# A change to a kernel

A Trainium2 kernel in raw Bass. Each change is traced through the code before it is run; then its result is given, and at the end why.

## The inputs

From the reference program:

~~~python
kernel_name = 'mk_xattn_ffn_d1_seqx_r8_d59c8d'
~~~

The reference program's inputs, by name, type and shape:

~~~text
x: float32 [64, 64, 256]
ctx_1024: float32 [64, 64, 128]
fside_BxSx2_0: float32 [64, 64, 2]
L0_xattn_Wq: float32 [256, 256]
L0_xattn_Wkv: float32 [128, 512]
L0_xattn_Wout: float32 [256, 256]
L0_xattn_bout: float32 [256]
L0_ffn_Wg: float32 [8, 256]
L0_ffn_W1: float32 [8, 176, 256]
L0_ffn_W2: float32 [8, 176, 256]
L0_ffn_W3: float32 [8, 256, 176]
~~~

## The kernel

This version passes the check below. Parts that the changes do not touch are left out, as marked.

~~~python
import math
from contextlib import ExitStack
import numpy as np
import concourse.bass as bass
from concourse import mybir
P = 128
ALU = mybir.AluOpType
ACT = mybir.ActivationFunctionType
F32 = mybir.dt.float32
FR = mybir.dt.float32r
BF16 = mybir.dt.bfloat16
I32 = mybir.dt.int32
U32 = mybir.dt.uint32
AX_X = mybir.AxisListType.X
MAGIC = 1.5 * 2.0 ** 23
EPS = 1e-5
class Turn:
    def __init__(self, i, c, u=2):
        self.i, self.c, self.u = i, c, u
    def plus(self, d):
        return Turn(self.i, self.c + d, self.u)
    def times(self, m, d=0):
        return self.i * (self.u * m) + (self.c * m + d)
    @property
    def n(self):
        return self.times(1)
    def slot(self, ring):
        return self.c % ring
    def round(self, ring):
        return self.i * (self.u // ring) + self.c // ring
    @property
    def par(self):
        return self.slot(2)
    @property
    def half(self):
        return self.round(2)
    def n_from(self, first):
        return not isinstance(self.i, int) or self.n >= first
    def within(self, end):
        return not isinstance(self.i, int) or 0 <= self.n < end
def xattn_ffn_kernel(nc, x, ctx_in, pos, Wq, Wkv, Wout, bout, Wg, W1, W2, W3, out):
    B, N, D = x.shape
    CD = ctx_in.shape[2]
    E, H, _ = W1.shape
    TOKENS = B * N
    T = TOKENS // P
    KC = D // P
# ... lines 48 to 51 left out
    TR = 4
    SCALE = float(np.float32(1.0) / np.sqrt(np.float32(HD)))
    H2 = 64
    HP = P + H2
    RC = TOKENS + P
    NBLK = 2 * TOKENS // P + E - 1
    SPARE = E - 1
# ... lines 59 to 64 stand in the diff
    out_rows = out.rearrange("b n d -> (b n) d")
    pos_rows = pos.rearrange("b n c -> (b n) c").rearrange("(t p) c -> p t c", p=P)
    routed = nc.dram_tensor("routed_rows", (E * RC + SPARE * P, RW), F32, kind="Internal").ap()
    results = nc.dram_tensor("result_rows", (2 * TOKENS, D), F32, kind="Internal").ap()
    with ExitStack() as es:
        def sb(name, shape, dt=F32):
            return es.enter_context(nc.sbuf_tensor(name, shape, dt))
        def sem(name):
            return es.enter_context(nc.semaphore(name))
        ps_s = es.enter_context(nc.psum_tensor("logit_banks", [P, RG * 512], F32))
        ps_qkv = es.enter_context(nc.psum_tensor("qkv_banks", [P, 1024], F32))
        ps_nd = es.enter_context(nc.psum_tensor("bank6", [P, 512], F32))
        ps_tr = es.enter_context(nc.psum_tensor("bank7", [P, 512], F32))
        banks = [ps_s[:, n * 512:(n + 1) * 512] for n in range(RG)] + [ps_qkv[:, 0:512], ps_qkv[:, 512:1024],
# ... lines 79 to 84 stand in the diff
        x_sb = sb("x_sb", [P, 2, D])
        ctx_sb = sb("ctx_sb", [P, 2, CD])
# ... lines 87 to 96 left out
        negmax = sb("negmax", [P, 2, HEADS])
        mT = sb("mT", [HEADS, 2, P])
# ... lines 99 to 105 stand in the diff
        top8 = sb("top8", [P, T, 8])
        idx8 = sb("idx8", [P, 8], U32)
        onehot = sb("onehot", [P, 2, E])
        chosen = sb("chosen", [P, E], BF16)
        seen = sb("seen", [P, E], BF16)
        place = sb("place", [P, E])
        place2 = sb("place2", [P, 2, E])
        slots = sb("slots", [P, TR, 2], I32)
        ident = sb("ident", [P, P])
        tri = sb("tri", [P, P], BF16)
        ones_bf = sb("ones_bf", [P, P], BF16)
        mask32 = sb("mask32", [P, 32])
        mask = sb("mask", [P, GH])
# ... lines 119 to 126 stand in the diff
        iota_ei = sb("iota_ei", [P, E], I32)
        region = sb("region", [P, E])
# ... lines 129 to 136 stand in the diff
        wout_sb = sb("wout_sb", [P, KC, D + E])
        wg_raw = sb("wg_raw", [E, D])
        wg_sum = sb("wg_sum", [E, 1])
# ... lines 140 to 174 stand in the diff
            late = early("late", [P, 6144])
            mid = early("mid", [P, 4096])
            xT = early("xT", [P, TR, 3 * P])
        pT = late[:, 0:2048]
        vst = late[:, 2048:4096].rearrange("p (t v c) -> p t v c", t=2, c=32)
        qm = late[:, 4096:6144].rearrange("p (t c b h k) -> p t c b h k", t=2, c=KC, b=2, h=GH)
# ... lines 181 to 184 left out
        ms = mid[:, 2048:3072]
        rope_b, rot = mid[:, 3072:3584], mid[:, 3584:4096]
        w12_lo = sb("w12_lo", [P, E, KC, 2 * H], FR)
        w3_lo = sb("w3_lo", [P, E, D], FR)
        x_hi = sb("x_hi", [P, 2, D], FR)
# ... lines 190 to 195 stand in the diff
        w_in = sem("w_in")
        wf1_in = sem("wf1_in")
        wf2_in = sem("wf2_in")
# ... lines 199 to 202 left out
        dve_const = sem("dve_const")
        dve_step = sem("dve_step")
        rope_tables = sem("rope_tables")
        wt_done = sem("wt_done")
# ... lines 207 to 215 left out
        s_done, max_done, mT_done, mT_sb, ms_in, st_done, exp_done, pv_done = (
            sem(s) for s in ("s_done", "max_done", "mT_done", "mT_sb", "ms_in", "st_done", "exp_done", "pv_done"))
# ... lines 218 to 223 left out
        top_done, rank_done, rank_read, slot_done = (
            sem(s) for s in ("top_done", "rank_done", "rank_read", "slot_done"))
        route_step = sem("route_step")
# ... lines 227 to 234 stand in the diff
            sem(s) for s in ("bT_done", "bT_sb", "h_done", "silu_done", "gated_done", "hT_done", "hT_sb",
                             "y_done", "y_copied"))
        y_out = [sem(f"y_out{n}") for n in range(RB)]
        dest_done = sem("dest_done")
        wdiff_done, wexp_done, wtop_done = sem("wdiff_done"), sem("wexp_done"), sem("wtop_done")
        wg_done, wg_sb = sem("wg_done"), sem("wg_sb")
# ... lines 241 to 247 stand in the diff
        NWB = NWT - 10
        wt_banks = [banks[0], banks[1], banks[2], banks[3]]
# ... lines 250 to 257 stand in the diff
                return 1, n // KC, n % KC
            if n < E * KC + E:
# ... lines 260 to 262 left out
        def weight_copy(n):
            kind, e, c = weight_bank(n)
            ps = wt_banks[n % 4]
            if kind == 3:
                rest = w3_hi[H2:P, e, 1, :]
                return (w3_hi[:, e].rearrange("p c d -> p (c d)"), ps[:, 0:2 * D],
                        [(w3_lo[:, e], ps[:, 0:D], w3_hi[:, e, 0, :]), (rest, ps[H2:P, D:2 * D], rest)])
            first = 0 if kind == 1 else H
# ... lines 271 to 282 left out
        def apart(eng):
            eng.sem_inc(waits_over, 1)
        def wait_past(eng, semaphore, value):
            if not (isinstance(value, int) and value <= 0):
                eng.wait_ge(semaphore, value)
        def pipeline(body):
            def do(stage, t, *args):
                if t.within(T):
                    stage(t, *args)
            for c in range(-6, T + 4):
                body(do, Turn(0, c, TR))
        def blocks(eng, body, after, prepare=None):
            def do(stage, b):
                if b.within(NBLK):
                    stage(b)
            for c in range(NBLK + after):
# ... lines 299 to 311 stand in the diff
            do_banks(range(NWA + 4, NWB))
            stage(Turn(0, 0, RB))
            do_banks(range(NWB, NWB + 4))
            stage(Turn(0, 1, RB))
# ... lines 316 to 321 left out
        def _(sp):
            def load_tile(t):
                wait_past(sp, xb_done, t.n - 1)
                wait_past(sp, xT_done, t.n - 1)
                sp.dma_start(x_sb[:, t.par, :], x_rows[bass.ds(t.times(P), P), :]).then_inc(in_tile[t.par], 16)
                sp.dma_start(ctx_sb[:, t.par, :], ctx_rows[bass.ds(t.times(P), P), :]).then_inc(in_tile[t.par], 16)
            load_tile(Turn(0, 0, TR))
            sp.dma_start(wg_raw[:], Wg).then_inc(wg_in, 16)
            sp.dma_start(wq_raw[:], Wq.rearrange("(c p) n -> p c n", p=P)).then_inc(wqk_in, 16)
            sp.dma_start(wkv_raw[:], Wkv).then_inc(wqk_in, 16)
            sp.dma_start(pos_sb[:], pos_rows).then_inc(pos_in, 16)
            load_tile(Turn(0, 1, TR))
            sp.dma_start(bout_sb[:], bout.rearrange("(a n) -> a n", a=1).broadcast_to([P, D])).then_inc(w_in, 16)
            sp.dma_start(wout_sb[:, :, 0:D], Wout.rearrange("(c p) n -> p c n", p=P)).then_inc(w_in, 16)
            def load_ffn(c):
# ... lines 337 to 349 stand in the diff
            def send_max(t):
                sp.wait_ge(mT_sb, t.n + 1)
                wait_past(sp, st_done, t.times(2))
                for r in range(RG):
                    sp.dma_start(ms[32 * r:32 * r + 1, :].rearrange("a (g n) -> a g n", n=P),
                                 mT[8 * r:8 * r + 8, t.par, :]).then_inc(ms_in, 16)
            def body(do, t):
# ... lines 357 to 359 left out
                if t.c == 2:
# ... lines 361 to 376 stand in the diff
                wait_past(sp, dest_done, b.n - RB + 1)
# ... lines 378 to 399 stand in the diff
            nc.gpsimd.memset(ident[:], 0.0).then_inc(pool_step, 1)
            nc.gpsimd.memset(mask32[:], 1.0).then_inc(pool_step, 1)
            nc.gpsimd.memset(tri[:], 1.0).then_inc(pool_step, 1)
            nc.gpsimd.memset(pad_row[:], 0.0).then_inc(pool_step, 1)
            pool.wait_ge(pool_step, 4)
            nc.gpsimd.affine_select(out=ident[:], in_=ident[:], compare_op=ALU.not_equal, fill=1.0, base=0,
# ... lines 406 to 413 left out
            nc.gpsimd.iota(dest_i[:], [[P, T], [TOKENS, 2]], base=0, channel_multiplier=1).then_inc(pool_const, 1)
            nc.gpsimd.iota(iota_ei[:], [[1, E]], base=0, channel_multiplier=0).then_inc(pool_const, 1)
            nc.gpsimd.iota(jrow_i[:], [[1, NBLK]], base=0, channel_multiplier=0).then_inc(pool_const, 1)
            nc.gpsimd.memset(pad_row[:, D:RW], float(NOWHERE)).then_inc(pool_const, 1)
# ... lines 418 to 469 left out
            def body(do, t):
# ... lines 471 to 497 left out
        def _(dve):
# ... lines 499 to 506 left out
            def rope(t):
# ... lines 508 to 517 left out
                for i in range(2):
# ... lines 519 to 521 left out
                    for x in range(2):
                        ins = V.tensor_tensor(
# ... lines 524 to 569 left out
            def mark_choices(t):
                dve.wait_ge(route_step, t.times(4, 2))
                V.tensor_tensor(onehot[:], iota_e[:].unsqueeze(1).broadcast_to([P, 2, E]),
                                idx8[:, 0:2].unsqueeze(2).broadcast_to([P, 2, E]), ALU.is_equal).then_inc(route_step, 1)
            def join_choices(t):
                dve.wait_ge(route_step, t.times(4, 3))
                wait_past(dve, rank_done, t.n)
                V.tensor_tensor(chosen[:], onehot[:, 0, :], onehot[:, 1, :], ALU.add).then_inc(top_done, 1)
# ... lines 578 to 583 stand in the diff
                dve.wait_ge(rank_read, t.n + 1)
                V.tensor_tensor(place2[:], onehot[:], place[:].unsqueeze(1).broadcast_to([P, 2, E]), ALU.mult)\
                    .then_inc(route_step, 1)
            def set_slots(t):
                dve.wait_ge(route_step, t.times(4, 4))
                wait_past(dve, scattered[t.slot(TR)], t.round(TR) * 32)
                with nc.allow_low_precision(reason="sums of one row number and zeros"):
                    V.tensor_reduce(slots[:, t.slot(TR), :], place2[:], AX_X, ALU.add).then_inc(slot_done, 1)
            steps = [0]
            def step(ins):
# ... lines 594 to 596 left out
            V.memset(ones_row[:], 1.0).then_inc(dve_const, 1)
            V.memset(vst, 0.0).then_inc(dve_const, 1)
# ... lines 599 to 605 stand in the diff
                for h in range(2):
                    ins = V.memset(ones_pair[64 * h:64 * h + 64, par, 16 * h + 8 * par:16 * h + 8 * par + 8], 1.0)
            ins.then_inc(dve_const, 1)
            dve.wait_ge(pool_const, N_POOL_CONST)
            V.tensor_reduce(mask[:], mask32[:].rearrange("p (a h) -> p h a", h=GH), AX_X, ALU.add)\
                .then_inc(dve_const, 1)
            step(V.tensor_copy(iota_e[:], iota_ei[:]))
            V.tensor_scalar(region[:], iota_e[:], float(RC), None, ALU.mult).then_inc(dve_const, 1)
            V.tensor_copy(jrow[:], jrow_i[:]).then_inc(dve_const, 1)
            V.tensor_copy(dest[:], dest_i[:]).then_inc(dve_const, 1)
            def prepare():
# ... lines 617 to 619 left out
                V.tensor_scalar(wg_c[:], wg_raw[:], wg_mean[:, 0:1], None, ALU.add).then_inc(wg_centred, 1)
# ... lines 621 to 648 left out
            def split_weights(which):
                for n in which:
# ... lines 651 to 653 left out
                    for lo, ps, hi in weight_copy(n)[2]:
                        ins = V.tensor_tensor(lo, ps, hi.bitcast(F32), ALU.subtract)
                    ins.then_inc(wt_sb, 1)
            def body(do, t):
# ... lines 658 to 677 left out
                if is_first(t, 5):
# ... lines 679 to 708 stand in the diff
                dve.wait_ge(silu_done, b.n + 1)
                wait_past(dve, hT_done, b.n - 1)
                V.tensor_tensor(gated[:, b.par, 0:H], act_h[:, b.par, :], ps_h[b.par][:, H:2 * H], ALU.mult)
                V.tensor_tensor(gated[:, b.par, HP:HP + H - P], act_h[:, b.par, P:H], ps_h[b.par][:, H + P:2 * H],
                                ALU.mult).then_inc(gated_done, 1)
            def split_hT(b):
                dve.wait_ge(hT_hi, b.n + 1)
                V.tensor_tensor(h_lo[:, b.par].rearrange("p c t -> p (c t)"), ps_hT[b.par][:, 0:2 * P],
                                h_hi[:, b.par].rearrange("p c t -> p (c t)").bitcast(F32), ALU.subtract).then_inc(hT_sb, 1)
# ... lines 718 to 727 stand in the diff
            dve.wait_ge(wtop_done, 1)
            V.reciprocal(wtop[:, 0, :], wsum[:]).then_inc(wtop_done, 1)
# ... lines 730 to 754 stand in the diff
            def copy_xT(t):
                act.wait_ge(xT_done, t.n + 1)
                wait_past(act, v_done, t.n - TR + 1)
                S.activation(xT[:, t.slot(TR)], ps_tr[:, 0:3 * P], ACT.Copy).then_inc(xT_sb, 1)
            def copy_v(t):
                act.wait_ge(v_done, t.n + 1)
                wait_past(act, pv_done, t.times(2, -2))
                for c in range(2):
                    into = vst[64 * c:64 * c + 64, t.par].rearrange("p (j q) c -> p j q c", q=2)
# ... lines 764 to 801 left out
            def copy_weights(which):
                for n in which:
                    act.wait_ge(wt_done, n + 1)
                    hi, ps, _ = weight_copy(n)
# ... lines 806 to 826 left out
            def body(do, t):
# ... lines 828 to 842 left out
                    sines()
# ... lines 844 to 850 stand in the diff
                S.activation(x_hi[:, b.par, :], ps_tr[:, 0:D], ACT.Copy).then_inc(bT_hi, 1)
            def copy_hT(b):
                act.wait_ge(hT_done, b.n + 1)
                wait_past(act, y_done, b.n - 1)
                S.activation(h_hi[:, b.par].rearrange("p c t -> p (c t)"), ps_hT[b.par][:, 0:2 * P], ACT.Copy)\
                    .then_inc(hT_hi, 1)
            def copy_y(b):
                act.wait_ge(y_done, b.n + 1)
                wait_past(act, y_out[b.slot(RB)], b.round(RB) * 16)
                S.activation(y_sb[:, b.slot(RB), :], ps_y[b.par][:, 0:D], ACT.Copy).then_inc(y_copied, 1)
            def silu(b):
                act.wait_ge(h_done, b.n + 1)
                wait_past(act, gated_done, b.n - 1)
                S.activation(act_h[:, b.par, :], ps_h[b.par][:, 0:H], ACT.Silu).then_inc(silu_done, 1)
# ... lines 865 to 869 left out
            last_weights(copy_weights, copy_xbT)
# ... lines 871 to 883 stand in the diff
            def transpose_x(t):
                pe.wait_ge(xn_done, t.n + 1)
                pe.wait_ge(in_tile[t.par], t.half * 32 + 32)
# ... lines 887 to 890 left out
                M.transpose(ps_tr[:, D:D + P], ctx_sb[:, t.par, :], ident[:]).then_inc(xT_done, 1)
# ... lines 892 to 922 left out
            def logits(t):
                pe.wait_ge(km_done, t.times(KC, KC))
                wait_past(pe, exp_done, t.times(2, -2))
                for b in range(2):
                    for c in range(KC):
                        for r in range(RG):
                            rows = slice(32 * r, 32 * r + 32)
# ... lines 930 to 937 left out
            def shifted_logits(t):
                pe.wait_ge(qm_done, t.n + 1)
                pe.wait_ge(max_done, upto2(t.times(2, 4)))
                for b in range(2):
                    for c in range(KC):
                        for r in range(RG):
                            rows = slice(32 * r, 32 * r + 32)
# ... lines 945 to 957 left out
            def attend(t, c):
# ... lines 959 to 977 left out
                ins.then_inc(pv_done, 1)
            def project_out(t):
                pe.wait_ge(norm_done, t.n + 1)
                for c in range(KC):
                    ins = M.matmul(ps_nd[:, 0:D + E], attnT[:, c * P:(c + 1) * P], wout_sb[:, c, :],
                                   start=(c == 0), stop=(c == KC - 1))
                ins.then_inc(out_done, 1)
            def rank(t):
                pe.wait_ge(top_done, t.n + 1)
                wait_past(pe, chosen_done, t.n)
# ... lines 988 to 993 stand in the diff
                transpose_weights(banks_of(t, slot))
            def transpose_weights(which):
                for n in which:
                    kind, e, c = weight_bank(n)
                    if n == 0:
                        pe.wait_ge(exp_done, 2 * T)
                        pe.wait_ge(wf1_in, 32)
                    if n == E * KC:
# ... lines 1002 to 1007 stand in the diff
                    if kind == 3:
                        for d in range(KC):
# ... lines 1010 to 1017 stand in the diff
                pe.wait_ge(wg_centred, 1)
                for c in range(KC):
                    ins = M.transpose(ps_nd[:, c * E:(c + 1) * E], wg_c[:, c * P:(c + 1) * P], ident[0:E, 0:E])
                ins.then_inc(wg_done, 1)
            def make_gate_weights():
                pe.wait_ge(wg_sb, 1)
                pe.wait_ge(w_in, 16 * N_W)
# ... lines 1025 to 1043 left out
            def body(do, t):
# ... lines 1045 to 1067 left out
            pe.wait_ge(chosen_done, T)
            pe.wait_ge(x1_done, T)
            M.matmul(ps_k[:, 0:E], ones_bf[:], seen[:], start=True, stop=True).then_inc(cnt_done, 1)
            def transpose_block(b):
                pe.wait_ge(blk_in[b.slot(RB)], b.round(RB) * 16 + 16)
                wait_past(pe, bT_sb, b.n)
                for c in range(KC):
                    ins = M.transpose(ps_tr[:, c * P:(c + 1) * P], xb[:, b.slot(RB), c * P:(c + 1) * P], ident[:])
                ins.then_inc(bT_done, 1)
            ahead = [pe.alloc_register(f"expert{n}") for n in range(RB + 2)]
# ... lines 1078 to 1083 stand in the diff
            def expert_of(b):
                return experts[b.c - first_known[0]]
# ... lines 1086 to 1095 left out
            def transpose_hidden(b):
# ... lines 1097 to 1099 left out
                M.transpose(ps_hT[b.par][:, P:2 * P], gated[:, b.par, P:HP + H2], ident[:]).then_inc(hT_done, 1)
            def result(b):
# ... lines 1102 to 1104 left out
                main, rest = w3_hi[:, bass.ds(e, 1), 0, :], w3_hi[:, bass.ds(e, 1), 1, :]
                parts = [(h_hi, 0, main), (h_hi, 0, w3_lo[:, bass.ds(e, 1), :]), (h_hi, 1, rest),
                         (h_lo, 0, main), (h_lo, 1, rest)]
                for n, (h, c, w) in enumerate(parts):
                    ins = M.matmul(ps_y[b.par][:, 0:D], h[:, b.par, c, :], w.rearrange("p a d -> p (a d)"),
# ... lines 1110 to 1116 stand in the diff
            def ffn_body(do, b):
                do(hidden, b)
# ... lines 1119 to 1140 left out
~~~

## The check

Each version is built for the chip and then run in the instruction-level simulator with its race detector on. The run must end, and the outputs must be finite and agree with the reference within bounds. A version can fail by a data race, a semaphore race, a deadlock, NaN or inf, wrong values, a read of memory that it has not written, or a refusal by the build. The simulator fills memory that was never written with NaN and refuses most reads of bytes that still belong to an earlier tile.

## Change 1, to the kernel above

~~~diff
--- before.py
+++ after.py
@@ -59,6 +59,11 @@
     NPAIR = T + 6
     RW = D + 1
     NOWHERE = 1 << 20
+    T1 = 20
+    FULL = 2 * T1 - E + 1
+    EARLY = 2 * T1 + E - 1
+    REST = NBLK - FULL
+    UNITS = T // 2
     assert N == 64 and P == 2 * N and T % 8 == 0 and CD == P and D == 2 * P
     x_rows = x.rearrange("b n d -> (b n) d")
     ctx_rows = ctx_in.rearrange("b n d -> (b n) d")
@@ -79,6 +84,7 @@
                                                                        ps_nd, ps_tr]
         ps_q, ps_a, ps_rank = ps_qkv[:, 0:D], ps_qkv[:, D:D + E], ps_qkv[:, D + E:D + 2 * E]
         ps_mT = ps_qkv[0:HEADS, D + 2 * E:D + 2 * E + P]
+        ps_half = ps_qkv[:, D + 2 * E + P:D + 3 * E + P]
         ps_k, ps_v = ps_qkv[:, 512:768], ps_qkv[:, 768:1024]
         xres = sb("xres", [P, T, D])
         exp_i = sb("exp_i", [1, NBLK], I32)
@@ -99,7 +105,6 @@
         ones_row = sb("ones_row", [P, N])
         rden = sb("rden", [P, D])
         attnT = sb("attnT", [P, D])
-        xs = sb("xs", [P, TR, 2, RW])
         gate_x = sb("gate_x", [P, TR + 1, E])
         gate_s = sb("gate_s", [P, E])
         gate_b = sb("gate_b", [P, E])
@@ -119,8 +124,6 @@
         ones_pair = sb("ones_pair", [P, 2, 32])
         bout_sb = sb("bout_sb", [P, D])
         pos_sb = sb("pos_sb", [P, T, 2])
-        ang = sb("ang", [P, 2, T, 2, 2])
-        turns = sb("turns", [P, 2 * T * 4])
         cos_t = sb("cos_t", [P, T, 4])
         sin_t = sb("sin_t", [P, T, 2, 4])
         iota_e = sb("iota_e", [P, E])
@@ -129,8 +132,6 @@
         dest_i = sb("dest_i", [P, T, 2], I32)
         dest = sb("dest", [P, T, 2])
         pad_row = sb("pad_row", [P, RW])
-        wq_raw = sb("wq_raw", [P, KC, D])
-        wkv_raw = sb("wkv_raw", [P, 2 * D])
         wq_p = sb("wq_p", [P, KC, D + E])
         wk_p = sb("wk_p", [P, D])
         wv_p = sb("wv_p", [P, 2, P])
@@ -140,35 +141,54 @@
         wg_mean = sb("wg_mean", [E, 1])
         wg_c = sb("wg_c", [E, D])
         w12a = sb("w12a", [P, E, D])
-        w12b = sb("w12b", [H - P, E, D])
+        w2a = sb("w2a", [P, E, D])
+        w12b = sb("w12b", [P, E, D])
         w12_hi = sb("w12_hi", [P, E, KC, 2 * H], FR)
         w3_raw = sb("w3_raw", [P, KC, E, HP + H2])
         w3_hi = sb("w3_hi", [P, E, 2, D], FR)
-        cntf = sb("cntf", [1, E])
-        nblk = sb("nblk", [1, E])
-        nblk2 = sb("nblk2", [1, E])
-        skip = sb("skip", [1, E])
-        blk_end = sb("blk_end", [1, E])
-        onesrow = sb("onesrow", [1, E])
+        onesrow = sb("onesrow", [1, 2 * E])
         jrow_i = sb("jrow_i", [1, NBLK], I32)
         jrow = sb("jrow", [1, NBLK])
-        ended = w3_raw[0:1].rearrange("p c e h -> p (c e h)")[:, 0:NBLK * E].rearrange("p (n e) -> p n e", e=E)
-        ended_n = w3_raw[0:1].rearrange("p c e h -> p (c e h)")[:, NBLK * E:2 * NBLK * E].rearrange("p (n e) -> p n e", e=E)
-        blk_exp = sb("blk_exp", [1, NBLK])
-        blk_first = sb("blk_first", [1, NBLK])
-        blk_row = sb("blk_row", [1, NBLK])
+        row_i = sb("row_i", [1, NBLK], I32)
+        half_cnt = sb("half_cnt", [1, E])
+        half_up = sb("half_up", [1, E])
+        half_down = sb("half_down", [1, E])
+        full_end = sb("full_end", [1, E + 1])
+        full_cnt = sb("full_cnt", [1, E])
+        full_skip = sb("full_skip", [1, E])
+        full_past = sb("full_past", [1, FULL, E])
+        full_jump = sb("full_jump", [1, FULL, E])
+        full_row = sb("full_row", [1, FULL])
+        full_exp = sb("full_exp", [1, FULL])
+        cntf = sb("cntf", [1, E])
         cnt_i = sb("cnt_i", [1, E], I32)
-        row_i = sb("row_i", [1, NBLK], I32)
+        all_up = sb("all_up", [1, E])
+        seg_cnt = sb("seg_cnt", [1, 2 * E])
+        seg_end = sb("seg_end", [1, 2 * E])
+        seg_from = sb("seg_from", [1, 2 * E + 1])
+        seg_skip = sb("seg_skip", [1, 2 * E])
+        rest_base = sb("rest_base", [1, 1])
+        rest_exp = sb("rest_exp", [1, REST])
+        rest_row = sb("rest_row", [1, REST])
+        spread = w3_raw[0:1].rearrange("p c e h -> p (c e h)")
+        seg_past = spread[:, 0:REST * 2 * E].rearrange("p (n s) -> p n s", s=2 * E)
+        seg_jump = spread[:, REST * 2 * E:2 * REST * 2 * E].rearrange("p (n s) -> p n s", s=2 * E)
         RB = 8
         xb = sb("xb", [P, RB, RW])
-        act_h = sb("act_h", [P, 2, H])
-        gated = sb("gated", [P, 2, HP + H2])
         kqT_third = sb("kqT_third", [P, 512])
         blk_dest = sb("blk_dest", [P, RB], I32)
         wdiff = sb("wdiff", [P, T])
         wexp = sb("wexp", [P, T])
         wsum = sb("wsum", [P, T])
         wtop = sb("wtop", [P, 2, T])
+        with ExitStack() as startup:
+            def first(name, shape):
+                return startup.enter_context(nc.sbuf_tensor(name, shape, F32))
+            wq_raw = first("wq_raw", [P, KC, D])
+            wkv_raw = first("wkv_raw", [P, 2 * D])
+            ang = first("ang", [P, 2, T, 2, 2])
+            turns = first("turns", [P, 2 * T * 4])
+        xs = sb("xs", [P, TR, 2, RW])
         with ExitStack() as attention:
             def early(name, shape):
                 return attention.enter_context(nc.sbuf_tensor(name, shape, F32))
@@ -190,6 +210,8 @@
         x_lo = sb("x_lo", [P, 2, D], FR)
         h_hi = sb("h_hi", [P, 2, 2, P], FR)
         h_lo = sb("h_lo", [P, 2, 2, P], FR)
+        act_h = sb("act_h", [P, 2, H])
+        gated = sb("gated", [P, 2, HP + H2])
         wqk_in = sem("wqk_in")
         wqk_ready = sem("wqk_ready")
         pos_in = sem("pos_in")
@@ -227,8 +249,8 @@
         chosen_done = sem("chosen_done")
         scattered = [sem(f"scattered{n}") for n in range(TR)]
         spare_in = sem("spare_in")
-        cnt_done, cnt_i_done, tab_step, row_done, pad_in, pad2_in = (
-            sem(s) for s in ("cnt_done", "cnt_i_done", "tab_step", "row_done", "pad_in", "pad2_in"))
+        cnt_done, cnt_i_done, tab_step, full_done, rest_done, pad_in = (
+            sem(s) for s in ("cnt_done", "cnt_i_done", "tab_step", "full_done", "rest_done", "pad_in"))
         blk_in = [sem(f"blk_in{n}") for n in range(RB)]
         bT_hi, hT_hi = sem("bT_hi"), sem("hT_hi")
         bT_done, bT_sb, h_done, silu_done, gated_done, hT_done, hT_sb, y_done, y_copied = (
@@ -241,7 +263,7 @@
         y_back = [sem(f"y_back{n}") for n in range(4)]
         half_done, o_done = sem("half_done"), sem("o_done")
         o_stored = [sem(f"o_stored{n}") for n in range(4)]
-        N_POOL_CONST, N_DVE_CONST, N_W = 9, 11, 2
+        N_POOL_CONST, N_DVE_CONST, N_W = 9, 10, 2
         NWT = 2 * E * KC + E
         SLOT_BANKS = (0, 4, 4, 0, 4, 4, 0, 0, 4, 4, 0, 0)
         NWA = sum(SLOT_BANKS)
@@ -250,8 +272,8 @@
         ps_h, ps_y, ps_hT = banks[0:2], banks[2:4], banks[4:6]
         woutT, boutT = late[:, 0:512], late[:, 512:768]
         y_sb = w12a[:, 0:RB, :]
-        y_in = mid[:].rearrange("p (v k a d) -> p v k a d", v=4, k=2, a=2)
-        o_sb = late[:, 0:2048].rearrange("p (v a d) -> p v a d", v=4, a=2)
+        y_in = w3_raw[:].rearrange("p c e h -> p (c e h)").rearrange("p (v k a d) -> p v k a d", v=4, k=2, a=2)
+        o_sb = w12b[:].rearrange("p e d -> p (e d)").rearrange("p (v a d) -> p v a d", v=4, a=2)
         y_half = rope_a[:].rearrange("p (a d) -> p a d", a=2)
         def weight_bank(n):
             if n < E * KC:
@@ -299,13 +321,17 @@
                 if prepare and c > RB and c < NBLK and (c - 2) % RB == 0:
                     prepare(c - 2)
                 body(do, Turn(0, c, RB))
-        def pad_experts(eng, first, padded):
-            eng.wait_ge(cnt_i_done, 1)
+        def unit_at(c):
+            first = EARLY + 10
+            return [v for v in range(T1 // 2) if first + (7 * v) // 5 == c]
+        def pad_experts(eng, first):
             counts = [eng.alloc_register(f"count{first + n}") for n in range(E // 2)]
             eng.load(counts, cnt_i[0:1, first:first + E // 2])
             for n, reg in enumerate(counts):
                 rows = eng.snap(reg, min_val=0, max_val=TOKENS)
-                eng.dma_start(routed[bass.ds(rows + (first + n) * RC, P), :], pad_row[:]).then_inc(padded, 16)
+                eng.dma_start(routed[bass.ds(rows + (first + n) * RC, P), :], pad_row[:]).then_inc(pad_in, 16)
+        def early_in(n, ring):
+            return len(range(n, EARLY, ring))
         def last_weights(do_banks, stage, prepare=lambda: None):
             do_banks(range(NWA, NWA + 4))
             prepare()
@@ -337,13 +363,17 @@
                 if c == 2:
                     sp.dma_start(w12a[:], W1[:, 0:P, :].rearrange("e h d -> h e d")).then_inc(wf1_in, 16)
                 if c == 4:
-                    sp.dma_start(w12b[:], W1[:, P:H, :].rearrange("e h d -> h e d")).then_inc(wf1_in, 16)
+                    sp.dma_start(w12b[0:H - P], W1[:, P:H, :].rearrange("e h d -> h e d")).then_inc(wf1_in, 16)
                 if c in (6, 8):
                     k = (c - 6) // 2
                     sp.dma_start(w3_raw[:, k, :, 0:H], W3[:, k * P:(k + 1) * P, :].rearrange("e p h -> p e h"))\
                         .then_inc(wf3_in, 16)
                     sp.dma_start(w3_raw[:, k, :, HP:HP + H - P],
                                  W3[:, k * P:(k + 1) * P, P:H].rearrange("e p h -> p e h")).then_inc(wf3_in, 16)
+                if c == 18:
+                    sp.dma_start(w2a[:], W2[:, 0:P, :].rearrange("e h d -> h e d")).then_inc(wf2_in, 16)
+                if c == 20:
+                    sp.dma_start(w12b[H2:H2 + H - P], W2[:, P:H, :].rearrange("e h d -> h e d")).then_inc(wf2_in, 16)
                 if 10 <= c < 10 + SPARE:
                     r0 = E * RC + (c - 10) * P
                     sp.dma_start(routed[r0:r0 + P, :], pad_row[:]).then_inc(spare_in, 16)
@@ -361,16 +391,7 @@
                     sp.wait_ge(pool_const, N_POOL_CONST)
                 load_ffn(t.c)
             pipeline(body)
-            sp.wait_ge(wt_done, E * KC)
-            sp.dma_start(w12a[:], W2[:, 0:P, :].rearrange("e h d -> h e d")).then_inc(wf2_in, 16)
-            sp.dma_start(w12b[:], W2[:, P:H, :].rearrange("e h d -> h e d")).then_inc(wf2_in, 16)
-            pad_experts(sp, 0, pad_in)
-            sp.wait_ge(row_done, 1)
-            sp.wait_ge(pad_in, 16 * (E // 2))
-            sp.wait_ge(pad2_in, 16 * (E // 2))
-            sp.wait_ge(spare_in, 16 * SPARE)
-            for par in range(TR):
-                sp.wait_ge(scattered[par], 32 * (T // TR))
+            back = results.rearrange("(k r) d -> k r d", k=2)
             def load_block(b):
                 wait_past(sp, bT_done, b.n - RB + 1)
                 apart(sp)
@@ -378,22 +399,55 @@
                 apart(sp)
                 row = sp.value_load(row_i[0:1, bass.ds(b.n, 1)], min_val=0, max_val=E * RC + (SPARE - 1) * P)
                 sp.dma_start(xb[:, b.slot(RB), :], routed[bass.ds(row, P), :]).then_inc(blk_in[b.slot(RB)], 16)
-            blocks(sp, lambda do, b: do(load_block, b), 0)
+            def load_results(v):
+                wait_past(sp, o_done, 2 * v - 6)
+                for k in range(2):
+                    sp.dma_start(y_in[:, v % 4, k],
+                                 back[k, v * 2 * P:(v + 1) * 2 * P, :].rearrange("(a p) d -> p a d", p=P))\
+                        .then_inc(y_back[v % 4], 16)
+            def store_unit(v):
+                sp.wait_ge(o_done, 2 * v + 2)
+                sp.dma_start(out_rows[v * 2 * P:(v + 1) * 2 * P, :].rearrange("(a p) d -> p a d", p=P), o_sb[:, v % 4])\
+                    .then_inc(o_stored[v % 4], 16)
+            sp.wait_ge(full_done, 1)
+            for par in range(TR):
+                sp.wait_ge(scattered[par], 32 * (T1 // TR))
+            loaded, stored = 0, 0
+            for c in range(NBLK):
+                if c == FULL:
+                    sp.wait_ge(rest_done, 1)
+                    sp.wait_ge(pad_in, 16 * E)
+                    sp.wait_ge(spare_in, 16 * SPARE)
+                    for par in range(TR):
+                        sp.wait_ge(scattered[par], 32 * (T // TR))
+                load_block(Turn(0, c, RB))
+                if c == RB:
+                    sp.wait_ge(cnt_i_done, 1)
+                    pad_experts(sp, 0)
+                    pad_experts(sp, E // 2)
+                if c == EARLY + 7:
+                    for n in range(RB):
+                        sp.wait_ge(y_out[n], 16 * early_in(n, RB))
+                    for v in range(4):
+                        load_results(v)
+                    loaded = 4
+                if c > EARLY + 8 and loaded < T1 // 2:
+                    store_unit(stored)
+                    load_results(loaded)
+                    stored, loaded = stored + 1, loaded + 1
+            while stored < T1 // 2:
+                store_unit(stored)
+                stored += 1
             for n in range(RB):
-                sp.wait_ge(y_out[n], 16 * ((NBLK - n + RB - 1) // RB))
-            back = results.rearrange("(k r) d -> k r d", k=2)
-            def load_results(i, u):
-                for k in range(2):
-                    r0 = i * (8 * P) + u * 2 * P
-                    sp.dma_start(y_in[:, u, k], back[k, bass.ds(r0, 2 * P), :].rearrange("(a p) d -> p a d", p=P))\
-                        .then_inc(y_back[u], 16)
+                sp.wait_ge(y_out[n], 16 * len(range(n, NBLK, RB)))
+            for v in range(T1 // 2, T1 // 2 + 4):
+                load_results(v)
+            for v in range(T1 // 2, UNITS):
+                store_unit(v)
+                if v + 4 < UNITS:
+                    load_results(v + 4)
             for u in range(4):
-                load_results(0, u)
-            with sp.Fori(1, T // 8) as i:
-                for u in range(4):
-                    sp.wait_ge(o_done, i * 8 + (2 * u - 6))
-                    apart(sp)
-                    load_results(i, u)
+                sp.wait_ge(o_stored[u], 16 * (UNITS // 4))
         @block.gpsimd
         def _(pool):
             nc.gpsimd.memset(minus_half[:], -0.5).then_inc(pool_const, 1)
@@ -578,6 +632,8 @@
             def place_tokens(t):
                 dve.wait_ge(rank_done, t.n + 1)
                 wait_past(dve, chosen_done, t.n)
+                if t.n == T1:
+                    V.tensor_copy(half_cnt[:], ps_half[0:1, :])
                 V.tensor_tensor(place[:], ps_rank, region[:], ALU.add).then_inc(rank_read, 1)
                 V.tensor_tensor(seen[:], seen[:], chosen[:], ALU.add).then_inc(chosen_done, 1)
             def select_places(t):
@@ -599,7 +655,6 @@
             V.memset(seen[:], 0.0).then_inc(dve_const, 1)
             V.memset(w3_raw[:, :, :, H:HP], 0.0)
             V.memset(w3_raw[:, :, :, HP + H - P:], 0.0).then_inc(dve_const, 1)
-            V.memset(gated[:], 0.0).then_inc(dve_const, 1)
             V.memset(ones_bf[:], 1.0).then_inc(dve_const, 1)
             step(V.memset(ones_pair[:], 0.0))
             for par in range(2):
@@ -679,30 +734,79 @@
                     prepare()
                 weights(t, 2)
                 weights(t, 3)
-            pipeline(body)
-            dve.wait_ge(cnt_done, 1)
-            dve.wait_ge(wt_done, E * KC + E)
+                full_blocks(t.c - T1 - 3)
             tabs = [0]
             def tab(ins):
                 tabs[0] += 1
                 ins.then_inc(tab_step, 1)
                 dve.wait_ge(tab_step, tabs[0])
+            def whole(into, count, shift):
+                tab(V.tensor_scalar(into, count, 1.0 / P, shift, ALU.mult, ALU.add))
+                tab(V.tensor_scalar(into, into, MAGIC, None, ALU.add))
+                tab(V.tensor_scalar(into, into, MAGIC, None, ALU.subtract))
+            DOWN, UP = -0.5 + 0.5 / P, (P - 1) / P - 0.5 + 0.5 / P
+            def full_blocks(step):
+                je = [1, FULL, E]
+                ends = full_end[:, 1:E + 1]
+                if step == 0:
+                    V.memset(full_end[:, 0:1], 0.0)
+                    dve.wait_ge(rank_read, T1 + 1)
+                    whole(half_down[:], half_cnt[:], DOWN)
+                if step == 1:
+                    tab(V.tensor_tensor_scan(ends, onesrow[:, 0:E], half_down[:], 0.0, ALU.mult, ALU.add))
+                    tab(V.tensor_scalar(ends, ends, float(FULL), None, ALU.min))
+                    tab(V.tensor_tensor(full_cnt[:], ends, full_end[:, 0:E], ALU.subtract))
+                    tab(V.tensor_scalar(full_skip[:], full_cnt[:], -float(P), float(RC), ALU.mult, ALU.add))
+                if step == 2:
+                    tab(V.tensor_tensor(full_past[:], jrow[:, 0:FULL].unsqueeze(2).broadcast_to(je),
+                                        ends.unsqueeze(1).broadcast_to(je), ALU.is_ge))
+                    tab(V.tensor_tensor(full_jump[:], full_past[:], full_skip[:].unsqueeze(1).broadcast_to(je), ALU.mult))
+                if step == 3:
+                    tab(V.tensor_reduce(full_row[:], full_jump[:], AX_X, ALU.add))
+                    tab(V.scalar_tensor_tensor(full_row[:], jrow[:, 0:FULL], float(P), full_row[:], ALU.mult, ALU.add))
+                    V.tensor_copy(row_i[:, 0:FULL], full_row[:])
+                if step == 4:
+                    tab(V.tensor_reduce(full_exp[:], full_past[:], AX_X, ALU.add))
+                    V.tensor_scalar(exp_i[:, 0:FULL], full_exp[:], float(E - 1), None, ALU.min).then_inc(full_done, 1)
+                if step == 5:
+                    whole(half_up[:], half_cnt[:], UP)
+            def rest_blocks(step):
+                js = [1, REST, 2 * E]
+                if step == 0:
+                    whole(all_up[:], cntf[:], UP)
+                if step == 1:
+                    V.tensor_tensor(seg_cnt[:, 0:E], half_up[:], full_cnt[:], ALU.subtract)
+                    tab(V.tensor_tensor(seg_cnt[:, E:2 * E], all_up[:], half_up[:], ALU.subtract))
+                    V.scalar_tensor_tensor(seg_from[:, 0:E], full_cnt[:], float(P), region[0:1, :], ALU.mult, ALU.add)
+                    V.scalar_tensor_tensor(seg_from[:, E:2 * E], half_up[:], float(P), region[0:1, :], ALU.mult, ALU.add)
+                    tab(V.memset(seg_from[:, 2 * E:2 * E + 1], float(E * RC)))
+                if step == 2:
+                    tab(V.tensor_tensor_scan(seg_end[:], onesrow[:], seg_cnt[:], float(FULL), ALU.mult, ALU.add))
+                    tab(V.tensor_tensor(seg_skip[:], seg_from[:, 1:2 * E + 1], seg_from[:, 0:2 * E], ALU.subtract))
+                    tab(V.scalar_tensor_tensor(seg_skip[:], seg_cnt[:], -float(P), seg_skip[:], ALU.mult, ALU.add))
+                    tab(V.tensor_scalar(rest_base[:], seg_from[:, 0:1], -float(P * FULL), None, ALU.add))
+                if step == 3:
+                    tab(V.tensor_tensor(seg_past, jrow[:, FULL:NBLK].unsqueeze(2).broadcast_to(js),
+                                        seg_end[:].unsqueeze(1).broadcast_to(js), ALU.is_ge))
+                if step == 4:
+                    tab(V.tensor_tensor(seg_jump, seg_past, seg_skip[:].unsqueeze(1).broadcast_to(js), ALU.mult))
+                if step == 5:
+                    tab(V.tensor_reduce(rest_row[:], seg_jump, AX_X, ALU.add))
+                if step == 6:
+                    tab(V.scalar_tensor_tensor(rest_row[:], jrow[:, FULL:NBLK], float(P), rest_row[:], ALU.mult, ALU.add))
+                    V.tensor_scalar(row_i[:, FULL:NBLK], rest_row[:], rest_base[:, 0:1], None, ALU.add)
+                if step == 7:
+                    tab(V.tensor_reduce(rest_exp[:], seg_past, AX_X, ALU.add))
+                if step == 8:
+                    tab(V.scalar_tensor_tensor(rest_exp[:], seg_past[:, :, E - 1], -float(E), rest_exp[:],
+                                               ALU.mult, ALU.add))
+                    tab(V.scalar_tensor_tensor(rest_exp[:], seg_past[:, :, 2 * E - 1], -float(E), rest_exp[:],
+                                               ALU.mult, ALU.add))
+                    V.tensor_copy(exp_i[:, FULL:NBLK], rest_exp[:]).then_inc(rest_done, 1)
+            pipeline(body)
+            dve.wait_ge(cnt_done, 1)
             tab(V.tensor_copy(cntf[:], ps_k[0:1, 0:E]))
             V.tensor_copy(cnt_i[:], cntf[:]).then_inc(cnt_i_done, 1)
-            tab(V.tensor_scalar(nblk[:], cntf[:], 1.0 / P, (P - 1) / P - 0.5 + 0.5 / P, ALU.mult, ALU.add))
-            tab(V.tensor_scalar(nblk[:], nblk[:], MAGIC, None, ALU.add))
-            tab(V.tensor_scalar(nblk2[:], nblk[:], MAGIC, None, ALU.subtract))
-            V.tensor_scalar(skip[:], nblk2[:], -float(P), float(RC), ALU.mult, ALU.add)
-            tab(V.tensor_tensor_scan(blk_end[:], onesrow[:], nblk2[:], 0.0, ALU.mult, ALU.add))
-            je = [1, NBLK, E]
-            tab(V.tensor_tensor(ended, jrow[:].unsqueeze(2).broadcast_to(je),
-                                blk_end[:].unsqueeze(1).broadcast_to(je), ALU.is_ge))
-            tab(V.tensor_tensor(ended_n, ended, skip[:].unsqueeze(1).broadcast_to(je), ALU.mult))
-            tab(V.tensor_reduce(blk_first[:], ended_n, AX_X, ALU.add))
-            tab(V.scalar_tensor_tensor(blk_row[:], jrow[:], float(P), blk_first[:], ALU.mult, ALU.add))
-            V.tensor_copy(row_i[:], blk_row[:]).then_inc(row_done, 1)
-            tab(V.tensor_reduce(blk_exp[:], ended, AX_X, ALU.add))
-            tab(V.tensor_scalar(exp_i[:], blk_exp[:], float(E - 1), None, ALU.min))
             tab(V.tensor_tensor(wdiff[:], top8[:, :, 1], top8[:, :, 0], ALU.subtract))
             V.tensor_tensor(wdiff[:], wdiff[:], rstd[:, 6:6 + T, 1], ALU.mult).then_inc(wdiff_done, 1)
             def gate(b):
@@ -718,10 +822,30 @@
             def split_xbT(b):
                 dve.wait_ge(bT_hi, b.n + 1)
                 V.tensor_tensor(x_lo[:, b.par, :], ps_tr[:, 0:D], x_hi[:, b.par, :].bitcast(F32), ALU.subtract).then_inc(bT_sb, 1)
+            def combine(v):
+                u = v % 4
+                dve.wait_ge(y_back[u], 32 * (v // 4) + 32)
+                wait_past(dve, o_done, 2 * v)
+                for a in range(2):
+                    t = 2 * v + a
+                    V.scalar_tensor_tensor(y_half[:, a], y_in[:, u, 0, a], wtop[:, 0, t:t + 1], xres[:, t, :],
+                                           ALU.mult, ALU.add).then_inc(half_done, 1)
+                wait_past(dve, o_stored[u], 16 * (v // 4))
+                for a in range(2):
+                    t = 2 * v + a
+                    dve.wait_ge(half_done, t + 1)
+                    V.scalar_tensor_tensor(o_sb[:, u, a], y_in[:, u, 1, a], wtop[:, 1, t:t + 1], y_half[:, a],
+                                           ALU.mult, ALU.add).then_inc(o_done, 1)
             def ffn_body(do, b):
                 do(gate, b)
                 do(split_hT, b.plus(-1))
                 do(split_xbT, b.plus(2))
+                rest_blocks(b.c - 2)
+                for v in unit_at(b.c):
+                    combine(v)
+            dve.wait_ge(pv_done, 2 * T)
+            V.memset(gated[:, :, H:HP], 0.0)
+            V.memset(gated[:, :, HP + H - P:HP + H2], 0.0)
             last_weights(split_weights, split_xbT)
             dve.wait_ge(wexp_done, 1)
             V.tensor_scalar(wsum[:], wexp[:], 1.0, None, ALU.add).then_inc(wtop_done, 1)
@@ -730,25 +854,9 @@
             dve.wait_ge(wtop_done, 2)
             V.tensor_tensor(wtop[:, 1, :], wexp[:], wtop[:, 0, :], ALU.mult).then_inc(wtop_done, 1)
             blocks(dve, ffn_body, 1)
-            def combine(i, u):
-                dve.wait_ge(y_back[u], i * 32 + 32)
-                wait_past(dve, o_done, i * 8 + 2 * u)
-                for a in range(2):
-                    t = i * 8 + (2 * u + a)
-                    V.scalar_tensor_tensor(y_half[:, a], y_in[:, u, 0, a], wtop[:, 0, bass.ds(t, 1)],
-                                           xres[:, bass.ds(t, 1), :].rearrange("p a d -> p (a d)"),
-                                           ALU.mult, ALU.add).then_inc(half_done, 1)
-                wait_past(dve, o_stored[u], i * 16)
-                for a in range(2):
-                    t = i * 8 + (2 * u + a)
-                    dve.wait_ge(half_done, t + 1)
-                    V.scalar_tensor_tensor(o_sb[:, u, a], y_in[:, u, 1, a], wtop[:, 1, bass.ds(t, 1)], y_half[:, a],
-                                           ALU.mult, ALU.add).then_inc(o_done, 1)
-            for u in range(4):
-                combine(0, u)
-            with dve.Fori(1, T // 8) as i:
-                for u in range(4):
-                    combine(i, u)
+            dve.wait_ge(wtop_done, 3)
+            for v in range(T1 // 2, UNITS):
+                combine(v)
         @block.scalar
         def _(act):
             S = nc.scalar
@@ -844,7 +952,6 @@
                 weights(t, 2)
                 weights(t, 3)
             pipeline(body)
-            pad_experts(act, E // 2, pad2_in)
             def copy_xbT(b):
                 act.wait_ge(bT_done, b.n + 1)
                 wait_past(act, h_done, b.n - 1)
@@ -871,13 +978,6 @@
             act.wait_ge(wdiff_done, 1)
             S.activation(wexp[:], wdiff[:], ACT.Exp).then_inc(wexp_done, 1)
             blocks(act, ffn_body, 2)
-            with act.Fori(0, T // 8) as i:
-                for u in range(4):
-                    act.wait_ge(o_done, i * 8 + (2 * u + 2))
-                    act.dma_start(out_rows[bass.ds(i * (8 * P) + u * 2 * P, 2 * P), :].rearrange(
-                        "(a p) d -> p a d", p=P), o_sb[:, u]).then_inc(o_stored[u], 16)
-            for u in range(4):
-                act.wait_ge(o_stored[u], 16 * (T // 8))
         @block.tensor
         def _(pe):
             M = nc.tensor
@@ -988,6 +1088,8 @@
                 pe.wait_ge(mT_sb, upto(t.n + 4))
                 pe.wait_ge(rope_done, upto(t.n + 5))
                 pe.wait_ge(gate_x_done, upto(t.n + 5))
+                if t.n == T1:
+                    M.matmul(ps_half, ones_bf[:], seen[:], start=True, stop=True)
                 M.matmul(ps_rank, tri[:], chosen[:], start=True, stop=False)
                 M.matmul(ps_rank, ones_bf[:], seen[:], start=False, stop=True).then_inc(rank_done, 1)
             def weights(t, slot):
@@ -1002,6 +1104,7 @@
                         pe.wait_ge(wf3_in, 64)
                     if n == E * KC + E:
                         pe.wait_ge(wf2_in, 32)
+                    wide, rest = (w12a, 0) if kind == 1 else (w2a, H2)
                     if n >= 4:
                         pe.wait_ge(wt_sb, n - 3)
                     ps = wt_banks[n % 4]
@@ -1010,8 +1113,9 @@
                             M.transpose(ps[:, d * P:(d + 1) * P], w3_raw[:, d, e, 0:P], ident[:])
                             ins = M.transpose(ps[:, D + d * P:D + (d + 1) * P], w3_raw[:, d, e, P:HP + H2], ident[:])
                     else:
-                        M.transpose(ps[:, 0:P], w12a[:, e, c * P:(c + 1) * P], ident[:])
-                        ins = M.transpose(ps[:, P:H], w12b[:, e, c * P:(c + 1) * P], ident[0:H - P, 0:H - P])
+                        M.transpose(ps[:, 0:P], wide[:, e, c * P:(c + 1) * P], ident[:])
+                        ins = M.transpose(ps[:, P:H], w12b[rest:rest + H - P, e, c * P:(c + 1) * P],
+                                          ident[rest:rest + H - P, rest:rest + H - P])
                     ins.then_inc(wt_done, 1)
             pe.wait_ge(pool_const, N_POOL_CONST)
             def transpose_wg():
@@ -1078,6 +1182,8 @@
             experts, first_known = [], [0]
             def load_experts(first):
                 count = min(RB + 2, NBLK - first) if isinstance(first, int) else RB + 2
+                if first + count > FULL:
+                    pe.wait_ge(rest_done, 1)
                 pe.load(ahead[:count], exp_i[0:1, bass.ds(first, count)])
                 first_known[0] = first if isinstance(first, int) else 0
                 experts[:] = [pe.snap(r, min_val=0, max_val=E - 1) for r in ahead[:count]]
@@ -1110,7 +1216,7 @@
                                    start=(n == 0), stop=(n == len(parts) - 1))
                 ins.then_inc(y_done, 1)
             def first_experts():
-                pe.wait_ge(wdiff_done, 1)
+                pe.wait_ge(full_done, 1)
                 load_experts(0)
             last_weights(transpose_weights, transpose_block, first_experts)
             pe.wait_ge(wt_sb, NWT)
~~~

### Trace

**Step 1. The diff in order.**
- Constants: T1 = 20, FULL = 41 − E, EARLY = 39 + E, REST, UNITS.
- `ps_half` is a new PSUM slice in the first qkv bank.
- `xs` moves. `ang`, `turns`, `wq_raw` and `wkv_raw` go into a `startup` stack that closes before `xs` is allocated.
- `w2a` is new and `w12b` grows to 128 partitions. Block-table buffers are replaced, and `act_h` and `gated` move after the attention buffers.
- Semaphores: `full_done` and `rest_done` replace `row_done`; `pad2_in` goes; N_DVE_CONST becomes 10.
- `y_in` now aliases `w3_raw`, and `o_sb` aliases `w12b`.
- `unit_at`, `pad_experts` and `early_in` are changed or new.
- SP: W2 loads at c = 18 and 20, a new block loop, result loads and output stores.
- DVE: half count, `full_blocks`, `rest_blocks`, `combine` inside the block loop.
- ACT: the pad and store loops are removed.
- PE: a half-count matmul, a split W2 source, and `rest_done` and `full_done` waits.

**Step 2. Shapes.** `y_sb = w12a[:, 0:RB, :]` and the logical sizes fit E = 8, with D = 256 and KC = 2. Then `w3_raw` holds 2·8·256 = 4096 floats per partition, and `y_in` needs 4·2·2·256 = 4096. `w12b` holds 2048 and `o_sb` needs 2048. FULL = 33 and EARLY = 47. T = 32 gives NBLK = 71, REST = 38, UNITS = 16. The two `spread` views take 2·38·16 = 1216 floats, inside 4096.

**Step 3. `ps_half`.** It covers columns 256+16+128 = 400 to 408, inside the 512-column bank. Its `start=True` clears the bits of the whole bank, but it is a single matmul placed before the rank group opens, so the rank sum is not cut. DVE copies it before the add that raises `rank_read`. The PE waits that keep later writes off this bank are partly left out. `rank(20)` waits `chosen_done` ≥ 20, so `seen` holds tiles 0 to 19.

**Step 4. Are FULL and EARLY sound counts?** Twenty tiles give 5120 choices. The sum of floors is at least (5120 − 8·127)/128 = 32.06, hence 33, equal to FULL. The sum of ceilings is at most 47.9, hence 47, equal to EARLY. The full blocks hold only rows of tiles 0 to 19, and later scatters land on other rows. `scattered[par]` ≥ 160 is five rounds of 32. Tile 20's scatter cannot help fill that count, since `set_slots(20)` first waits for 5·32. The arithmetic holds.

**Step 5. `full_blocks(t.c - T1 - 3)`.** Step 0 runs at c = 23 and waits `rank_read` ≥ 21, an increment of DVE's own `place_tokens(20)`. The offset of `place_tokens` in the body is left out; an offset of at most 3 satisfies it. Step 5 runs at c = 28, and the pipeline reaches T+3 = 35 for T = 32.

**Step 6. Memory reuse.** The startup buffers take 2048+2048+1024+1024 = 6144 bytes, and `xs` takes 4·2·257·4 = 8224, so with stack order `xs` covers them all and `late` does not overlap them. The first `xs` writes are left out. `gated` overlaps the old attention space; its pad memsets follow `dve.wait_ge(pv_done, 2 * T)`. The rest of `gated` is written by `gate` before each transpose. W1's rest rows use partitions 0 to H−P and W2's use 64 upwards, so the c = 20 load does not touch bytes that PE is still reading. PE's start partition of 64 is a legal row start.

**Step 7. `spread` against `y_in`.** `rest_blocks` uses `w3_raw` partition 0 at c = 4 to 10. SP waits `rest_done` at c = 33 and loads results at c = 54, so those accesses are ordered. PE finished its W3 transposes before DVE's last weight split, which precedes this use.

**Step 8. SP's first results load, c = 54.** It waits for every y block below 47. SP has already issued blocks 0 to 54, and block 46 needs nothing above about 50, so this wait can be met. Units 0 to 3 are loaded and `loaded` = 4.

**Step 9. Can SP's first `store_unit` be met?** At c = 55, `c > EARLY + 8` is 55 > 55, false. At c = 56 SP issues `load_block` for block 56, then `store_unit(0)`, which begins `sp.wait_ge(o_done, 2 * v + 2)`, that is `o_done` ≥ 2. Block 57 stands after this wait in SP's stream. Only `combine` raises `o_done`.

**Step 10. When does DVE run `combine(0)`?** `unit_at(c)` has first = EARLY + 10 = 57 and (7·0)//5 = 0, so it runs at c = 57. In `ffn_body` the order there is `gate(57)`, `split_hT(56)`, `split_xbT(59)`, then `combine(0)`.

`gate(57)` waits `silu_done` ≥ 58. `silu(57)` waits `h_done` ≥ 58. That needs block 57 transposed, and `transpose_block` waits `blk_in[57 % 8 = 1]` ≥ 7·16+16 = 128. SP has loaded blocks 1, 9, 17, 25, 33, 41 and 49 into slot 1, which is 7·16 = 112. The eighth is block 57, behind SP's wait. `split_xbT(59)` would need block 59 as well.

So SP waits for `o_done` ≥ 2, DVE waits on ACT, ACT on PE, PE on `blk_in[1]`, and that on SP.

**Step 11. Could lookahead or another T break the cycle?** `load_block` lets SP run eight blocks ahead of the transposes, but SP's own instruction stops it at block 56. No other queue loads blocks, since ACT has no load left. The gap is one trip (EARLY + 9 against EARLY + 10), so it does not depend on E. With T = 24, NBLK = 55 and DVE never reaches c = 57, so `while stored < T1 // 2` would wait for `o_done` before the later combines could fill it; SP loads those results only after that loop. By these waits alone, that stalls too. The cycle holds for T = 32 and larger.

**Step 12. Remaining places.** `pad_experts` at c = 8 waits `cnt_i_done`, which DVE raises before its block loop, and pads rows past each count, away from full blocks. PE's `rest_done` wait comes when first + 10 > 33, long after DVE's c = 10. Final stores wait `o_stored` ≥ 64, four per slot.

**Step 13. Weighing.** The cycle of steps 9 and 10 is met on every schedule. The possible earlier faults are a bank conflict around `ps_half` or a first write to `xs` over startup data; both depend on left-out lines, and nothing printed shows either. The forecast is a hang at SP's wait for `o_done` ≥ 2 after block 56.

Verdict before the run: it deadlocks (chance of passing: 4 in 100).

### Result

The version deadlocked.

~~~text
DeadlockException: Deadlock detected!
simulate(): machine quiescent with 6 timeline(s) still parked — deadlock:
  Core 0: PE waits for SP, SP waits for DVE, DVE waits for ACT, ACT waits for PE.
  Core 0: PE is stuck at I-16118 (EventSemaphore, just before kernel.py:1179): blk_in1 (Sem181) is 112 and must be >= 128. SP I-1522 (DMACopy, kernel.py:401) would add 16, but comes 9 instructions after I-1501, where SP is stuck; 1 more instruction would add to it.
  Core 0: SP is stuck at I-1501 (DMACopy, kernel.py:410): o_done (Sem218) is 0 and must be >= 2. DVE I-5958 (TensorScalarPtr, kernel.py:837) would add 1, but comes 13 instructions after I-5937, where DVE is stuck; 31 more instructions would add to it.
  Core 0: DVE is stuck at I-5937 (TensorTensor, kernel.py:824): bT_hi (Sem188) is 57 and must be >= 58. ACT I-7950 (Activation, kernel.py:958) would add 1, but comes 1 instruction after I-7949, where ACT is stuck; 13 more instructions would add to it.
  Core 0: ACT is stuck at I-7949 (EventSemaphore, just before kernel.py:958): bT_done (Sem190) is 57 and must be >= 58. PE I-16120 (Matmult, kernel.py:1179) would add 1, but comes 2 instructions after I-16118, where PE is stuck; 13 more instructions would add to it.
  Core 0: PL is stuck at I-3375 (EventSemaphore, just before kernel.py:543): y_copied (Sem198) is 53 and must be >= 54. ACT I-7953 (Activation, kernel.py:967) would add 1, but comes 3 instructions after I-7949, where ACT is stuck; 17 more instructions would add to it.
~~~

## Trying a fix

Steps 9 and 10 found it: SP needs `o_done` 2 while `blk_in1` is 112. DVE stops earlier, in `split_xbT(57)` of trip 55 (`bT_hi` 57). Trip 57 needs block 59 before `combine(0)`; later units also need stores paced by `unit_at`, preserving early output and prefetch.

~~~diff
--- before.py
+++ after.py
@@ -432,5 +432,5 @@
                         load_results(v)
                     loaded = 4
-                if c > EARLY + 8 and loaded < T1 // 2:
+                if unit_at(c - 4) and loaded < T1 // 2:
                     store_unit(stored)
                     load_results(loaded)
~~~

Stores 0 to 5 move to SP trips 61, 62, 63, 65, 66 and 68, two blocks beyond what each combine's trip needs. Each result reload still precedes its consumer in a satisfiable order, and units 6 to 9 drain after all 71 blocks are issued. The `dest_done` chain is partly left out. The main remaining risk is a race or wrong value in late code that the deadlock hid, such as result reads beside later scatters. Chance of passing: 77 in 100.

The patched version passed the check.

The run confirms that the order can be met and that no hidden race or wrong value stopped it; it was not run on a chip. The patch cures the fault. Two blocks of slack are more than the order needs, and output stores 0 to 5 issue later in SP's stream. "later units also need stores paced by `unit_at`" is false: one store per trip from 61 also meets the needed trips. T = 24 remains to mend.

## Why change 1 failed

The rule comes from the code and the message: a queue's wait must not depend on work that stands behind it on the same queue. Before the change SP issued every block before any result load, and the output stores stood on ACT after its block loop, so no store wait could hold back a block. A chip would hang too; the Trainium skill's debugging-hangs page names unsatisfiable semaphore waits as a cause of hangs.

The trace in hindsight. Steps 9 and 10 decided it.

Step 11's "The gap is one trip (EARLY + 9 against EARLY + 10)" is right as trip numbers but understates the shortfall in blocks: `combine(0)` needs three more block loads, 57 to 59. By the waits alone, its stall for T = 24 stays in the patched version, because DVE's block loop ends before trip 57 and `combine(0)` never runs.

Step 10 traces the cycle through `gate(57)`; DVE in fact stops two trips before that.

Step 7 is off by one in "at c = 4 to 10": `rest_blocks(b.c - 2)` first touches `seg_past` in its step 3, so the accesses to `w3_raw` run from c = 5 to 10. The ordering that step 7 claims is unaffected.

The message confirms T = 32, with 1 + 31 increments of `o_done` left. The doubts on `ps_half` and the first `xs` writes rested on left-out lines. The patched version leaves both unchanged and passed, so the check found no fault there.

To carry over. When result loads and stores are interleaved into the queue that also loads blocks, compare the last block issued before each new wait with the furthest block, lookahead stages included, that the awaited engine must pass first.
